# Graph network layer: edge messages, normalisation, neighbour sums and node MLP

A Trainium2 kernel in Tile, and a series of changes to it. Each change is traced through the code, then its result is given.

edges_main walks NG groups of up to four 128-edge tiles as a software pipeline: it gathers node rows, runs the edge MLP on the tensor engine, and adds one-hot segment sums into a per-piece SBUF accumulator acc. When a piece closes, mid_chunk turns its nodes into x1d, htab and the fp16 high and low halves in h2, sliced by tick between other work. The same loop counts edges into blocks cnt[b]; early() and again() already multiply finished h2 tiles by byte-wide blocks, note the number of tiles done in XB[b] and store the partial sum in part[b]. agg_main multiplies the remaining h2 tiles from XB[b] to NT, takes in the partial sums and runs the output MLP. The framework derives semaphores from tile accesses, PSUM accumulation groups are marked by start and stop, and an on-chip verdict selects a general fallback path.

## The inputs

The reference program's inputs, by name, type and shape:

~~~text
x: float32 [6250, 128]
src: int32 [200000]
dst: int32 [200000]
edge_attr_64: float32 [200000, 64]
edge_weight: float32 [200000]
L0_gnn_We1: float32 [64, 128]
L0_gnn_be1: float32 [128]
L0_gnn_We2: float32 [128, 128]
L0_gnn_be2: float32 [128]
L0_gnn_Wt: float32 [1, 128]
L0_gnn_bt: float32 [128]
L0_gnn_Wn1: float32 [256, 128]
L0_gnn_bn1: float32 [128]
L0_gnn_Wn2: float32 [128, 128]
L0_gnn_bn2: float32 [128]
L1_gnn_W1: float32 [128, 128]
L1_gnn_b1: float32 [128]
L1_gnn_W2: float32 [128, 128]
L1_gnn_b2: float32 [128]
~~~

## The kernel

This version passes the check below. Parts that the changes do not touch are left out, as marked.

~~~python
import math
from contextlib import ExitStack
import concourse.bass as bass
import concourse.tile as tile
from concourse import mybir
F32 = mybir.dt.float32
F16 = mybir.dt.float16
I32 = mybir.dt.int32
U8 = mybir.dt.uint8
AF = mybir.ActivationFunctionType
OP = mybir.AluOpType
AX = mybir.AxisListType
PSUM = bass.MemoryType.PSUM
DRAM = bass.MemoryType.DRAM
P = 128
GT = 4
LD = 2
EPS = 1e-5
CLAMPED = "clamped to this range on chip"
SE, SW = 192, 384
LC = 200
STEP = 7
MOST = 255
KEEP = 0.85
CAP = 10
MORE = 2
STOP = 8
FIRST, UNTIL, EVERY = 0.35, 0.55, 1
EARLY = 300
CUTS = (0.2, 0.3, 0.38, 0.45, 0.5, 0.55, 0.59, 0.63, 0.67, 0.71, 0.745, 0.78, 0.81, 0.84, 0.87, 0.9,
        0.925, 0.95, 0.98)
CUTS_B = (0.35, 0.6, 0.8, 0.93)
Z = 4.5
def spread_of(m, z=Z):
    return m * (1.0 - 1.0 / (9 * m) + z / (3.0 * math.sqrt(m))) ** 3
class Piece:
    def __init__(self, lo, hi, groups, wmax):
        self.lo, self.hi, self.groups, self.wmax = lo, hi, groups, wmax
        self.next_lo = None
# ... lines 40 to 121 left out
    def reach(self, t, n):
        return int(math.ceil(self.span(t, n))) + 1
# ... lines 124 to 196 left out
def build(tc, a, out, n_nodes, n_edges):
    nc = tc.nc
    pl = Plan(n_nodes, n_edges)
    NT = (n_nodes + P - 1) // P
    NTF = n_nodes // P
    NREM = n_nodes - NTF * P
    ET, NG, NA, NBG, TA = pl.ET, pl.NG, pl.NA, pl.NBG, pl.TA
    EPAD = ET * P
    NR = pl.NR
    groups = pl.groups
    WMAX, AW = pl.wmax, pl.awmax
    SEG = pl.NRP // P
    NLC = (ET + LC - 1) // LC
    NRUN = [len(r) for r in pl.runs]
    NC = (n_nodes + 511) // 512
    NBL = len(pl.blocks)
    HB = (NT + 1) // 2
    ONE = 512 // NT
    with ExitStack() as ctx:
        consts = ctx.enter_context(tc.tile_pool(name="consts", bufs=1))
        dram = ctx.enter_context(tc.tile_pool(name="dram", bufs=1, space=DRAM))
        gtab = dram.tile([n_nodes, 3 * 64], F32, name="gtab")
        htab = dram.tile([n_nodes, 2 * P], F16, name="htab")
        x1d = dram.tile([n_nodes, P], F32, name="x1d")
        wide = [SE if i < pl.NE else SW for i in range(NBL)]
        cnt = [dram.tile([P, NT * wide[i]], F16 if i < pl.NE else U8, name=f"cnt{i}") for i in range(NBL)]
        part = [dram.tile([P, SW], F32, name=f"part{i}") for i in range(NBL)]
        XB = [0] * NBL
        srcT = consts.tile([P, ET], I32, name="srcT")
        def cload(name, shape):
            t = consts.tile(shape, F32, name=name)
            nc.sync.dma_start(t, a[name])
            return t
        def row_ap(ap, off, parts, n):
            return bass.AP(tensor=ap.tensor, offset=ap.offset + off, ap=[[0, parts], [1, n]])
        def cbcast(name):
            t = consts.tile([P, P], F32, name=name + "_b")
            nc.sync.dma_start(t, row_ap(a[name], 0, P, P))
            return t
        def ccol(name):
            t = consts.tile([P, 1], F32, name=name + "_c")
# ... lines 238 to 240 left out
        wn1a = consts.tile([P, P], F32, name="wn1a")
        nc.sync.dma_start(wn1a, a["Wn1"][0:P, :])
        bn1 = cbcast("bn1")
        NI = max(512, NT * AW)
        iotah = consts.tile([P, NI], F16, name="iotah")
        iotapf = consts.tile([P, 1], F32, name="iotapf")
        ident = consts.tile([P, P], F32, name="ident")
        identh = consts.tile([P, P], F16, name="identh")
        onesh = consts.tile([P, P], F16, name="onesh")
        dl = consts.tile([P, ET], F16, name="dl")
        dl2 = consts.tile([P, ET], F16, name="dl2")
        key = consts.tile([P, TA], F32, name="key")
        key2 = consts.tile([P, TA], F16, name="key2")
        basei = consts.tile([1, NR], I32, name="basei")
        bad = consts.tile([P, 12 + NLC], F32, name="bad")
        flagi = consts.tile([1, 1], I32, name="flagi")
        mx = consts.tile([P, sum(NRUN)], F32, name="mx")
        mn = consts.tile([P, 2 * NLC + 2], F32, name="mn")
        keep = consts.tile([P, 1], F32, name="keep")
        most = consts.tile([1, NT], F32, name="most")
# ... lines 261 to 263 left out
        def lead(bp):
            cuts = [0] + list(range(NG, NR, 400)) + [NR]
            wid = max(b - a for a, b in zip(cuts[:-1], cuts[1:]))
            for c0, c1 in zip(cuts[:-1], cuts[1:]):
                n = c1 - c0
                rr = bp.tile([1, 2, wid], F32, name="rr")
                sg = bp.tile([1, 2, wid], I32, name="sg")
# ... lines 271 to 278 left out
                rel = bp.tile([1, wid], F32, name="rel")[:, 0:n]
# ... lines 280 to 292 left out
            v = bp.tile([P, 3, SEG], I32, name="sv", bufs=1)
            q = bp.tile([P, 4, SEG], F32, name="sq", bufs=1)
# ... lines 295 to 300 left out
            f = bp.tile([P, 2, SEG], F32, name="sf", bufs=1)
# ... lines 302 to 305 left out
            o = bp.tile([P, 4, SEG], F32, name="so", bufs=1)
# ... lines 307 to 311 left out
        def keys(bp, c):
            t0, t1 = c * LC, min((c + 1) * LC, ET)
            n, m = t1 - t0, max(0, min(t1, TA) - t0)
            b3 = bp.tile([P, 3, LC], I32, name="b3")
# ... lines 316 to 318 left out
            d = bp.tile([P, LC], I32, name="dd")
# ... lines 320 to 322 left out
            if m:
                rw = bp.tile([P, LC], F32, name="rw")
# ... lines 325 to 333 left out
            ai = bp.tile([P, LC], I32, name="ai")
# ... lines 335 to 346 left out
            f = bp.tile([P, LC], F32, name="d3")
            nc.vector.tensor_sub(f[:, 0:m], d[:, 0:m], b3[:, 2, 0:m])
            yield 1
            eq = bp.tile([P, LC], F16, name="eq")
# ... lines 351 to 359 left out
        def fits(bp, t0, t1):
            r = 0
            for i, d in enumerate((dl, dl2)):
                for u, n, _ in pl.runs[i]:
                    if t0 <= u < t1:
                        v = d[:, u:u + n]
                        if u + 1 == ET:
                            v = bp.tile([P, 1], F32, name="dlast")
# ... lines 368 to 376 left out
        def verdict(bp, bps):
            lim = bp.tile([P, sum(NRUN)], F32, name="lim")
            nc.sync.dma_start(lim, row_ap(a["lim_rows"], 0, P, sum(NRUN)))
            yield 1
            yield 1
            nc.vector.tensor_sub(mx, mx, lim)
            nc.vector.tensor_reduce(bad[:, 4:5], mx, AX.X, OP.max)
            yield 1
            nc.vector.tensor_reduce(bad[:, 5:6], mn, AX.X, OP.min)
            nc.vector.tensor_scalar(bad[:, 5:6], bad[:, 5:6], -1.0, None, op0=OP.mult)
            yield 1
            nc.vector.tensor_reduce(bad[0:1, 6:7], most, AX.X, OP.max)
            nc.vector.tensor_scalar(bad[0:1, 6:7], bad[0:1, 6:7], float(-MOST), None, op0=OP.add)
            m0 = bp.tile([P, 1], F32, name="m0")
            nc.vector.tensor_reduce(m0, bad, AX.X, OP.max)
            yield 1
            pm = bps.tile([1, P], F32, name="pm", tag="o1")
            nc.tensor.transpose(pm, m0, ident)
            yield 1
            m1 = bp.tile([1, 1], F32, name="m1")
            nc.vector.tensor_reduce(m1, pm, AX.X, OP.max)
            m3 = bp.tile([1, 1], F32, name="m3")
            nc.vector.tensor_scalar(m3, m1, 0.0, None, op0=OP.is_gt)
            nc.vector.tensor_copy(flagi, m3)
        def stats(pool, x4, k, mv, rows=P):
            st = pool.tile([P, 4, 6], F32, name="stat")
            for j in range(k):
                nc.vector.bn_stats(st[:rows, j], x4[:rows, j])
                nc.vector.bn_aggr(mv[:rows, j], st[:rows, j])
        def normal(h4, x4, k, rs, nm, o, rows=P):
            for j in range(k):
                nc.scalar.activation(h4[:rows, j], x4[:rows, j], AF.Relu,
                                     bias=nm[:rows, o + j:o + j + 1], scale=rs[:rows, o + j:o + j + 1])
        def node_chunks(a0, a1):
            res, s = [], a0
            while s < a1:
                if s == NTF:
                    res.append((s, 1, NREM))
                    s += 1
                else:
                    k = min(4, min(a1, NTF) - s)
                    res.append((s, k, P))
                    s += k
            return res
        def rows_of(ap, s, k, rows):
            if rows == P:
                return ap[s * P:(s + k) * P, :].rearrange("(j p) c -> p j c", p=P)
            return ap[s * P:s * P + rows, :].rearrange("(j p) c -> p j c", j=1)
        def nodes_in(wp, pp, hv):
# ... lines 426 to 433 left out
            g4s = [wp.tile([P, 4, 192], F32, name=f"g4{i}", bufs=1) for i in range(4)]
            def fetch(b):
                for s, k, rows in b:
                    x4 = wp.tile([P, 4, P], F32, name="x4", bufs=nch)
                    nc.sync.dma_start(x4[:rows, :k], rows_of(a["x"], s, k, rows))
                    xs[s] = x4
            def roots(b, mv):
                k, rows = 4 * (len(b) - 1) + b[-1][1], b[0][2]
                v, w, y, u, nm = (wp.tile([P, 8], F32, name=f"nt{i}")[:rows, :k] for i in range(5))
# ... lines 443 to 459 left out
            def moments(b, mv):
                st = wp.tile([P, 8, 6], F32, name="st8")
# ... lines 462 to 471 left out
            def norms():
                prev = iter(())
                for b in batches + [None]:
                    if b is not None:
                        mv = wp.tile([P, 8, 2], F32, name="mv")
# ... lines 477 to 497 left out
            def turn(s, k, rows):
                pt[s] = pp.tile([P, 4, P], F32, name="pt")
                for j in range(k):
                    nc.tensor.transpose(pt[s][:, j, :rows], hv[:rows, s + j], ident[:rows, :rows])
            def copy(s, k, rows):
                hT[s] = wp.tile([P, 4, P], F32, name="hT")
                nc.scalar.activation(hT[s][:, :k, :rows], pt[s][:, :k, :rows], AF.Copy)
            def prod(s, k, rows):
                pg[s] = pp.tile([P, 4, P], F32, name="pg")
                for j in range(k):
                    nc.tensor.matmul(pg[s][:rows, j], hT[s][:, j, :rows], wn1a, start=True, stop=True)
            def store(s, k, rows):
                g4 = g4s[s // 4 % 4]
                nc.vector.tensor_add(g4[:rows, :k, 0:P], pg[s][:rows, :k],
                                     bn1[:rows, None, :].to_broadcast([rows, k, P]))
                nc.sync.dma_start(rows_of(gtab, s, k, rows), g4[:rows, :k])
# ... lines 514 to 522 left out
            for c in range(nch + 3):
# ... lines 524 to 533 left out
                yield 1
        def gather(dst, tab, idx):
            nc.gpsimd.indirect_dma_start(
                out=dst, out_offset=None, in_=tab,
                in_offset=bass.IndirectOffsetOnAxis(ap=idx, axis=0))
        def onehot(dst, w, cols, at=0):
# ... lines 540 to 551 left out
        def add_h(x4, s, k, rows, h2):
            h = h2[:, s:s + k].rearrange("p j a c -> p j (a c)").bitcast(F32)
            nc.vector.tensor_add(x4[:rows, :k], x4[:rows, :k], h[:rows])
        def mid_chunk(wp, pp, get, s, k, rows, h2, tag, q, x4=None):
            hl = h2[:, s:s + k]
            if x4 is None:
                x4 = wp.tile([P, 4, P], F32, name="xm")
                nc.sync.dma_start(x4[:rows, :k], rows_of(a["x"], s, k, rows))
                yield "d"
                yield "d"
                yield "v"
                add_h(x4, s, k, rows, h2)
            st = wp.tile([P, 4, 6], F32, name="stm")
            mv = wp.tile([P, 4, 2], F32, name="mvm")
            for j0 in range(0, k, 2):
                j1 = min(j0 + 2, k)
                yield "p"
                pn = pp.tile([P, 2, P], F32, name="pn", tag=tag)
                for j in range(j0, j1):
                    c = (s + j) * P
                    nc.tensor.matmul(pn[:rows, j - j0], get(0, c, rows), wn2, start=True, stop=False)
                    nc.tensor.matmul(pn[:rows, j - j0], get(1, c, rows)[0:1], bn2r, start=False, stop=True)
                nc.vector.tensor_add(x4[:rows, j0:j1], pn[:rows, :j1 - j0], x4[:rows, j0:j1])
            q.dma_start(rows_of(x1d, s, k, rows), x4[:rows, :k])
            for j in range(k):
                yield "v"
                nc.vector.bn_stats(st[:rows, j], x4[:rows, j])
            for j in range(k):
                yield "v"
                nc.vector.bn_aggr(mv[:rows, j], st[:rows, j])
            y, nm = (wp.tile([P, 4], F32, name=f"nm{i}") for i in range(2))
            v, u = (wp.tile([P, 4], F32, name=f"nv{i}") for i in range(2))
            yield "v"
            for _ in newton(*(t[:rows, :k] for t in (v, y, u, nm)), mv[:rows, :k]):
                yield "v"
            h4 = wp.tile([P, 4, P], F32, name="h4b")
            for j in range(k):
                yield "a"
                nc.scalar.activation(h4[:rows, j], x4[:rows, j], AF.Relu,
                                     bias=nm[:rows, j:j + 1], scale=y[:rows, j:j + 1])
            yield "v"
            nc.vector.tensor_copy(hl[:rows, :, 0], h4[:rows, :k])
            yield "v"
            nc.vector.tensor_sub(hl[:rows, :, 1], h4[:rows, :k], hl[:rows, :, 0])
            q.dma_start(rows_of(htab, s, k, rows),
                        hl[:rows].rearrange("p j a c -> p j (a c)"))
            c, e = max(s * P, pl.blo[pl.NE]), (s + k - 1) * P + rows
            if c < e:
                yield "v"
                nc.vector.tensor_reduce(most[:, s:s + 1], get(1, c, e - c)[0:1], AX.X, OP.max)
        def out_chunk(wp, pp, cols, s, k, rows, h2, xt=None):
            n = (k - 1) * P + rows
            if xt is None:
                x4 = wp.tile([P, 4, P], F32, name="xo")
                nc.sync.dma_start(x4[:rows, :k], rows_of(x1d, s, k, rows))
            else:
                x4 = xt[1][:, s - xt[0]:s - xt[0] + k]
            pt = pp.tile([P, 4, P], F32, name="pt3", tag="o1")
            for j in range(k):
                for i in range(2):
                    nc.tensor.matmul(pt[:, j, :rows], h2[:rows, s + j, i], identh[:rows, :rows],
                                     start=(i == 0), stop=(i == 1))
            yield k * 0.107
            v = wp.tile([P, 4 * P], F32, name="v")
            nc.vector.tensor_add(v[:, :n], pt.rearrange("p j c -> p (j c)")[:, :n], cols)
            yield 0.01
            p = pp.tile([P, 4 * P], F32, name="pu", tag="o1")
            nc.tensor.matmul(p[:, :n], w1, v[:, :n], start=True, stop=True)
            yield k * 0.213
            u = wp.tile([P, 4 * P], F32, name="u")
            nc.scalar.activation(u[:, :n], p[:, :n], AF.Relu, bias=b1, scale=1.0)
            yield 0.01
            q = pp.tile([P, 4, P], F32, name="pq", tag="o1")
# ... lines 625 to 627 left out
            y = wp.tile([P, 4, P], F32, name="y")
            nc.vector.tensor_add(y[:rows, :k], q[:rows, :k],
                                 b2[:rows, None, :].to_broadcast([rows, k, P]))
            y2 = wp.tile([P, 4, P], F32, name="y2")
# ... lines 632 to 639 left out
        DVE, ACT = mybir.EngineType.DVE, mybir.EngineType.Activation
        def edges_main(h2, late):
            with ExitStack() as c2:
                lp = c2.enter_context(tc.tile_pool(name="eload", bufs=2))
                gp = c2.enter_context(tc.tile_pool(name="egath", bufs=7))
                wp = c2.enter_context(tc.tile_pool(name="ework", bufs=2))
                ap = c2.enter_context(tc.tile_pool(name="eacc", bufs=3))
                mp = c2.enter_context(tc.tile_pool(name="emid", bufs=2))
                pA = c2.enter_context(tc.tile_pool(name="epA", bufs=1, space=PSUM))
                pK = c2.enter_context(tc.tile_pool(name="epK", bufs=1, space=PSUM))
# ... lines 650 to 654 left out
                def ready_piece(i):
                    p = pl.p0[i]
                    k = pl.p0[i - 1].hi - p.lo if i else 0
                    t = ap.tile([P, 2, asz], F32, name="acc")
                    cur["next"] = t
                    for part in range(2):
                        for c in range(k, p.hi - p.lo, 256):
                            e = min(c + 256, p.hi - p.lo)
                            clear.append(lambda part=part, c=c, e=e: nc.vector.memset(t[:, part, c:e], 0.0))
                def open_piece(i):
                    while clear:
                        clear.pop(0)()
                    p, t = pl.p0[i], cur["next"]
                    if i:
                        q, old = pl.p0[i - 1], cur["acc"]
                        k = q.hi - p.lo
                        nc.vector.tensor_copy(t[:, :, 0:k], old[:, :, p.lo - q.lo:p.lo - q.lo + k])
                    cur.update(i=i, acc=t)
                def close_piece():
                    p, t = pl.p0[cur["i"]], cur["acc"]
                    get = lambda r, c, n: t[:, r, c - p.lo:c - p.lo + n]
                    for s, k, rows in node_chunks(p.lo // P, p.next_lo // P):
                        todo.append((get, s, k, rows))
                def load(L):
                    c0, c1 = L * LD * GT * P, min((L + 1) * LD * GT * P, EPAD)
                    e = lp.tile([64, LD * GT * P], F32, name="ea")
                    nc.sync.dma_start(e[:, 0:c1 - c0], a["eaT"][:, c0:c1])
                    tb = lp.tile([P, LD * GT * P], F32, name="tb")
                    nc.sync.dma_start(tb[:, 0:c1 - c0], row_ap(a["ew"], c0, P, c1 - c0))
                    ld[L] = (e, tb)
                def fetch(g):
                    t0, k, w = groups[g]
                    G4 = gp.tile([P, GT, 192], F32, name="G4")
# ... lines 688 to 690 left out
                def gate(g):
# ... lines 692 to 695 left out
                    d["tw"] = wp.tile([P, GT * P], F32, name="tw")
                    nc.scalar.activation(d["tw"][:, :n], tb[:, o:o + n], AF.Sigmoid, bias=bt, scale=wtc)
                def first(g):
# ... lines 699 to 702 left out
                    d["p1"] = pA.tile([P, GT * P], F32, name="p1", tag="p1")
                    nc.tensor.matmul(d["p1"][:, :n], we1, e[:, o:o + n], start=True, stop=True)
                def relu1(g):
                    d = st[g]
                    n = d["n"]
                    d["r1"] = wp.tile([P, GT * P], F32, name="r1")
                    nc.scalar.activation(d["r1"][:, :n], d["p1"][:, :n], AF.Relu, bias=be1, scale=1.0)
                def second(g):
                    d = st[g]
                    n = d["n"]
                    p = pA.tile([P, GT * P], F32, name="pb2")
                    nc.tensor.matmul(p[:, :n], we2, d["r1"][:, :n], start=True, stop=True)
                    d["ef"] = wp.tile([P, GT * P], F32, name="ef")
# ... lines 716 to 724 left out
                banks = [pK.tile([P, 512], F32, name=f"pk{i}") for i in range(4)]
                turn = {"at": 0}
                LAST = int(UNTIL * NG)
# ... lines 728 to 739 left out
                def one_hots(g):
# ... lines 741 to 744 left out
                    for t in range(t0, t0 + k):
                        w = tile_of[t][4]
                        n = NT * w
                        R = wp.tile([P, NI], F16, name="R", bufs=8)
# ... lines 749 to 751 left out
                    if tile_of[t0 + k - 1][1] >= pl.ND - 1:
                        C = wp.tile([P, GT, NT], F16, name="C", bufs=3)
# ... lines 754 to 757 left out
                def count(g, j):
                    if not 0 <= g < NG or j >= groups[g][1] or groups[g][0] + j >= TA:
                        return
                    t = groups[g][0] + j
                    b, gi, t0, n, w, o = tile_of[t]
                    R = hot[t][0]
                    obs[t] = st[g]["G4"][:, j, P:192].bitcast(F16)
                    dense = gi >= pl.ND
                    if b != kst["b"]:
                        kst.update(b=b, blk=blk_of(b), i=0)
                    xm = NT if w <= ONE else HB
                    parts = [(0, xm)] + ([(xm, NT)] if xm < NT else [])
                    if t == t0:
                        kst["ps"] = [ring() for _ in parts]
                    ps = kst["ps"]
                    last = t == t0 + n - 1
                    for c, (x0, x1) in enumerate(parts):
                        nc.tensor.matmul(ps[c][:, :(x1 - x0) * w], obs[t], R[:, x0 * w:x1 * w],
                                         start=(t == t0), stop=(last and not (dense and t == t0)))
                        if dense and t == t0:
                            nc.tensor.matmul(
                                ps[c][:, :(x1 - x0) * w].rearrange("p (x w) -> p x w", w=w)[:, :, 0],
                                obs[t - 1], hot[t - 1][1][:, x0:x1], start=False, stop=last)
                    hot.pop(t - 8, None)
                    obs.pop(t - 8, None)
                    if not last:
                        return
                    blk = kst["blk"]
                    if dense:
                        if kst["i"] % 4 == 0:
                            k = min(4, len(pl.blocks[b]) - kst["i"])
                            kst["regs"] = regs(ACT, pl.o_a + gi, k, SW - AW)
                        v = kst["regs"][kst["i"] % 4]
                        kst["i"] += 1
                        at = bass.ds(v, w)
                    else:
                        kst["i"] += 1
                        at = slice(o, o + w)
                    for (x0, x1), q in zip(parts, ps):
                        nc.scalar.activation(
                            blk[:, x0:x1, at], q[:, :(x1 - x0) * w].rearrange("p (x w) -> p x w", w=w), AF.Copy)
                    if kst["i"] == len(pl.blocks[b]):
                        for c in range(8):
                            stores.append((b, blk, NT * c // 8, NT * (c + 1) // 8))
                stores = []
                def store():
                    if stores:
                        b, blk, x0, x1 = stores.pop(0)
                        nc.sync.dma_start(cnt[b][:, x0 * wide[b]:x1 * wide[b]],
                                          blk[:, x0:x1].rearrange("p x w -> p (x w)"))
                def ready():
                    return min([c[2] for c in active] + [c[1] for c in todo] + [pl.p0[cur["i"]].lo // P])
                def early():
                    for b in range(pl.NE, NBL):
                        while b >= kst["b"] or any(x[0] == b for x in stores):
                            yield 0
                        xe = min(ready(), (LAST - cur["g"] - 4) // EVERY)
                        if xe < 4:
                            return
                        p = banks[3][:, 0:SW]
                        prev = None
                        for x in range(xe + 1):
                            if x < xe:
                                if x % 4 == 0:
                                    n = min(4, xe - x)
                                    u = wp.tile([P, 4, SW], U8, name="eu")
                                    nc.sync.dma_start(u[:, 0:n].rearrange("p x w -> p (x w)"),
                                                      cnt[b][:, x * SW:(x + n) * SW])
                                    if x == 0:
                                        yield 1
                                f = wp.tile([P, SW], F16, name="ef16")
                                if x % 2:
                                    nc.vector.tensor_copy(f, u[:, x % 4])
                                else:
                                    nc.scalar.activation(f, u[:, x % 4], AF.Copy)
                            if prev is not None:
                                for i in range(2):
                                    nc.tensor.matmul(p, h2[:, x - 1, i], prev, start=(x == 1 and i == 0),
                                                     stop=(x == xe and i == 1))
                            prev = f
                            yield 1
                        t = wp.tile([P, SW], F32, name="part")
                        nc.scalar.activation(t, p, AF.Copy)
                        nc.sync.dma_start(part[b], t)
                        XB[b] = xe
                def again():
                    n = MORE * SW
                    slots = []
                    for r in raws[1:]:
                        for o in range(0, NT * SW - 3 * n + 1, 3 * n):
                            slots.append((r[:, o:o + n].rearrange("p (x w) -> p x w", w=SW),
                                          r[:, o + n:o + 3 * n].bitcast(F16).rearrange("p (x w) -> p x w", w=SW)))
                    plan = []
                    def ahead():
                        for b in range(pl.NE, NBL):
                            if XB[b]:
                                continue
                            if cur["last"]:
                                return
                            x1 = min(ready(), NTF)
                            for x in range(0, x1, MORE):
                                yield b, x, min(x + MORE, x1), x1
                    src = ahead()
                    LA, LW = len(slots) - 2, 2
                    k, p = 0, None
                    while True:
                        while len(plan) < k + LA:
                            c = next(src, None)
                            if c is None:
                                break
                            plan.append(c)
                            b, x0, x1, _ = c
                            t, _ = slots[(len(plan) - 1) % len(slots)]
                            nc.sync.dma_start(t[:, 0:x1 - x0].rearrange("p x w -> p (x w)"),
                                              cnt[b][:, x0 * SW:x1 * SW])
                            if len(plan) > LA:
                                break
                        for i in ([k + LW] if k else range(LW + 1)):
                            if i < len(plan):
                                b, x0, x1, _ = plan[i]
                                t, f = slots[i % len(slots)]
                                m = (x1 - x0 + 1) // 2
                                nc.vector.tensor_copy(f[:, 0:m], t[:, 0:m])
                                if x1 - x0 > m:
                                    nc.scalar.activation(f[:, m:x1 - x0], t[:, m:x1 - x0], AF.Copy)
                        if k == len(plan):
                            return
                        b, x0, x1, xe = plan[k]
                        if x0 == 0:
                            p = banks[b % 2][:, 0:SW]
                        f = slots[k % len(slots)][1]
                        for x in range(x0, x1):
                            for i in range(2):
                                nc.tensor.matmul(p, h2[:, x, i], f[:, x - x0], start=(x == 0 and i == 0),
                                                 stop=(x + 1 == xe and i == 1))
                        XB[b] = x1
                        k += 1
                        if x1 == xe:
                            t = wp.tile([P, SW], F32, name="part")
                            nc.scalar.activation(t, p, AF.Copy)
                            nc.sync.dma_start(part[b], t)
                        yield x1 == xe
                def mix(g, j0):
                    if not 0 <= g < NG:
                        return
                    d = st[g]
                    if j0 == 0:
                        d["pz"] = pA.tile([P, GT, P], F32, name="pz")
                    for j in range(j0, min(j0 + 2, d["k"])):
                        nc.tensor.matmul(d["pz"][:, j], d["ef"][:, j * P:(j + 1) * P], wn1b,
                                         start=True, stop=True)
                def pre(g):
                    d = st[g]
                    k = d["k"]
                    d["z"] = wp.tile([P, GT, P], F32, name="z")
                    nc.vector.tensor_add(d["z"][:, :k], d["pz"][:, :k], d["G4"][:, :k, 0:P])
                def act(g):
                    d = st[g]
                    k = d["k"]
                    d["hi"] = wp.tile([P, GT, P], F16, name="hi")
                    nc.scalar.activation(d["hi"][:, :k], d["z"][:, :k], AF.Relu)
                def low(g):
                    d = st[g]
                    k = d["k"]
                    d["lo"] = wp.tile([P, GT, P], F16, name="lo")
                    nc.vector.scalar_tensor_tensor(d["lo"][:, :k], d["z"][:, :k], 0.0, d["hi"][:, :k],
                                                   op0=OP.max, op1=OP.subtract)
                def sel(g):
                    d = st[g]
                    k, w = d["k"], d["w"]
                    d["S"] = wp.tile([P, GT, WMAX], F16, name="S")
                    onehot(d["S"][:, :k, :w], w, dl[:, d["t0"]:d["t0"] + k])
                def seg(g):
                    d = st[g]
                    k, w = d["k"], d["w"]
                    p = pA.tile([P, 2, WMAX], F32, name="ps", tag="ps")
# ... lines 934 to 942 left out
                def put(g):
# ... lines 944 to 950 left out
                    nc.vector.tensor_add(acc[:, :, bass.ds(v, w)], acc[:, :, bass.ds(v, w)],
                                         p[:, :, :w])
                    if g + 4 == pc.groups[1] and g + 4 < NG:
                        ready_piece(cur["i"] + 1)
                    if g + 1 == pc.groups[1]:
                        close_piece()
                        if g + 1 < NG:
                            open_piece(cur["i"] + 1)
                def run(f, g):
                    if 0 <= g < NG:
                        f(g)
                active, held = [], {}
                def hold():
                    p = pl.p0[-1]
                    for s, k, rows in node_chunks(p.lo // P, p.next_lo // P)[-2:]:
                        t = mp.tile([P, k, P], F32, name=f"xl{s}", bufs=1)
                        nc.sync.dma_start(t[:rows], rows_of(a["x"], s, k, rows))
                        held[s] = (t, s, k, rows)
                def tick(kinds, most=1):
                    if clear and "v" in kinds:
                        clear.pop(0)()
                        return True
                    while len(active) < most and todo:
                        c = todo.pop(0)
                        it = mid_chunk(mp, pA, *c, h2, "ps", nc.sync, held.get(c[1], (None,))[0])
                        active.append([it, next(it), c[1], (c[2] + 1) // 2])
                    for c in active:
                        if c[1] in kinds:
                            c[3] -= c[1] == "p"
                            c[1] = next(c[0], None)
                            if c[1] is None:
                                active.remove(c)
                            return True
                    return False
                more, whole, soon = None, True, early()
# ... lines 986 to 989 left out
                for g in range(NG + 5):
                    cur.update(end=g >= NG, last=g >= NG + 2, g=g)
                    most = 1 if groups[min(g, NG - 1)][0] < TA else 2
                    if g % LD == 0 and (g // LD + 1) * LD < NG:
                        load(g // LD + 1)
                    run(fetch, g)
# ... lines 996 to 1015 left out
                    count(g - 3, 2)
                    if FIRST * NG < g < G3 and g % EVERY == 0:
                        next(soon, 0)
                    if (g - 4) * GT > TA and not stores and g < NG - STOP:
                        more = more or again()
                        whole = next(more, True)
                    mix(g - 2, 0)
# ... lines 1023 to 1027 left out
                    run(seg, g - 3)
                    if g == NG - 12:
                        for i in range(FIRSTS):
                            nc.sync.dma_start(places[i], cnt[0][:, i * STEP * SE:(i + 1) * STEP * SE].bitcast(U8))
                    if g == NG - 6:
                        hold()
                    if g == NG - 2:
                        for c in held.values():
                            add_h(*c, h2)
                    if g >= NG and not whole:
                        whole = next(more, True)
                    next(late, None)
                    store()
                while stores:
                    store()
                for _ in late:
                    pass
                n = 0
                while todo or active or clear:
                    if not active:
                        tick("dvap", 4)
                    for _ in range(len(active)):
                        c = active[0]
                        if tick("dvap", 4) and c in active:
                            active.append(active.pop(0))
                    n += 1
                    if n % 3 == 0 and not whole and not todo and all(c[3] <= 0 for c in active):
                        whole = next(more, True)
                while not whole:
                    whole = next(more, True)
        def agg_main(h2):
            with ExitStack() as c2:
                GB = 9
                LA, LW = len(places), 4
                fp = c2.enter_context(tc.tile_pool(name="afull", bufs=LW + 2))
                gp = c2.enter_context(tc.tile_pool(name="agath", bufs=GB))
                wp = c2.enter_context(tc.tile_pool(name="awork", bufs=2))
                cp = c2.enter_context(tc.tile_pool(name="aacc", bufs=1))
                pK = c2.enter_context(tc.tile_pool(name="apK", bufs=2, space=PSUM))
                pD = c2.enter_context(tc.tile_pool(name="apD", bufs=2, space=PSUM))
                pO = c2.enter_context(tc.tile_pool(name="apO", bufs=3, space=PSUM))
                c2.enter_context(tc.manual_schedule())
                todo, active = [], []
                acca = cp.tile([P, pl.CA + SW], F32, name="acca")
                accb = [cp.tile([P, p.hi - p.lo], F32, name=f"accb{i}") for i, p in enumerate(pl.pb)]
                zeros = cp.tile([P, SW], F32, name="zeros")
                s = pl.pb[0].lo // P
                xt = (s, cp.tile([P, NT - s, P], F32, name="xt"))
# ... lines 1076 to 1094 left out
                def finish_b():
# ... lines 1096 to 1106 left out
                    else:
                        emit(p.lo, accb[i], p.lo, p.next_lo)
                steps = [(b, x0, min(x0 + STEP, NT)) for b in range(NBL) for x0 in range(XB[b], NT, STEP)]
                counts, bytes8, parts = {}, {}, {}
                def load(i):
                    if i >= len(steps):
                        return
                    b, x0, x1 = steps[i]
                    w = wide[b]
                    t = places[i % LA]
                    if b < pl.NE:
                        t = t.bitcast(F16)
                    (counts if b < pl.NE else bytes8)[i] = t.rearrange("p (x w) -> p x w", w=w)
                    if i >= FIRSTS:
                        nc.sync.dma_start(t[:, 0:(x1 - x0) * w], cnt[b][:, x0 * w:x1 * w])
                def load_part(b):
                    if b < NBL and XB[b]:
                        parts[b] = cp.tile([P, SW], F32, name="cp", bufs=3)
                        nc.sync.dma_start(parts[b], part[b])
                def widen(i):
                    if i not in bytes8:
                        return
                    t, n = bytes8.pop(i), steps[i][2] - steps[i][1]
                    f = counts[i] = fp.tile([P, STEP, SW], F16, name="cf")
                    m = (4 * n + 3) // 7
                    nc.vector.tensor_copy(f[:, 0:m], t[:, 0:m])
                    if m < n:
                        nc.scalar.activation(f[:, m:n], t[:, m:n], AF.Copy)
                gb = {}
                def pool_load(g):
                    t0, k, w = pl.bgroups[g]
                    H4 = gp.tile([P, GT, 2, P], F16, name="H4")
# ... lines 1139 to 1141 left out
                def pool_mm(g):
                    t0, k, w = pl.bgroups[g]
                    H4 = gb.pop(g)
                    S = wp.tile([P, GT, WMAX], F16, name="S2")
                    onehot(S[:, :k, :w], w, dl2[:, t0:t0 + k])
                    p = pD.tile([P, WMAX], F32, name="pa")
# ... lines 1148 to 1191 left out
                def side(most=1):
                    while len(active) < most and todo:
                        c = todo.pop(0)
                        active.append(out_chunk(wp, pO, *c, h2, xt if c[1] >= xt[0] else None))
                    spent = 0.0
                    for it in list(active):
                        t = next(it, None)
                        if t is None:
                            active.remove(it)
                        spent += t or 0.0
                    return spent
                TG, LAG = 4.0, 9.0
                now, pg, mm, pt = 0.0, 0, 0, 0
                for i in range(LA):
                    load(i)
                sp = verdict(cp, pO)
                while pg < min(NBG, GB):
                    pool_load(pg)
                    pg += 1
# ... lines 1211 to 1213 left out
                for i, (b, x0, x1) in enumerate(steps):
                    if x0 == XB[b]:
                        prev, p = p, pK.tile([P, 512], F32, name="pc")
                        load_part(b + 1)
                    t = counts.pop(i)
                    w = wide[b]
                    for x in range(x0, x1):
                        rows = P if x < NTF else NREM
                        for j in range(2):
                            nc.tensor.matmul(p[:, 0:w], h2[:rows, x, j], t[:rows, x - x0, :],
                                             start=(x == XB[b] and j == 0), stop=(x == NT - 1 and j == 1))
                    now += 2 * (x1 - x0) * w / 2400.0
                    while pt < mm:
                        pool_put(pt)
                        pt += 1
# ... lines 1229 to 1267 left out
        def spread(acc, wp, pp, t, hi, lo, deg):
            dd = wp.tile([P, NC], F32, name="dd")
            di = wp.tile([P, 1], I32, name="di")
            nc.sync.dma_start(di, a["dstT"][:, bass.ds(t, 1)])
            df = wp.tile([P, 1], F32, name="df")
# ... lines 1273 to 1275 left out
            for c in range(NC):
                s = wp.tile([P, 512], F16, name="fs", bufs=2)
                nc.vector.tensor_scalar(s, iotah[:, 0:512], dd[:, c:c + 1], None, op0=OP.is_equal)
                p = pp.tile([P, 512], F32, name="fp", bufs=2)
# ... lines 1280 to 1283 left out
                if deg:
                    p2 = pp.tile([P, 512], F32, name="fp2", bufs=2)
# ... lines 1286 to 1288 left out
        def edges_general(acc):
            with tc.tile_pool(name="fw", bufs=1) as wp, \
                    tc.tile_pool(name="fpp", bufs=1, space=PSUM) as pp:
                nc.vector.memset(acc, 0.0)
                with tc.For_i(0, ET, 1) as t:
                    ix = wp.tile([P, 1], I32, name="ix")
                    nc.sync.dma_start(ix, a["srcT"][:, bass.ds(t, 1)])
                    G = wp.tile([P, 192], F32, name="fG")
                    gather(G, gtab, ix)
                    e = wp.tile([64, P], F32, name="fe")
                    nc.sync.dma_start(e, a["eaT"][:, bass.ds(t * P, P)])
                    tb = wp.tile([P, P], F32, name="ftb")
                    tr = wp.tile([1, P], F32, name="ftr")
                    nc.sync.dma_start(tr, a["ew"][bass.ds(t * P, P)].rearrange("(o p) -> o p", o=1))
                    nc.gpsimd.partition_broadcast(tb, tr)
                    p1 = pp.tile([P, P], F32, name="f1")
                    nc.tensor.matmul(p1, we1, e, start=True, stop=True)
                    r1 = wp.tile([P, P], F32, name="fr1")
                    nc.scalar.activation(r1, p1, AF.Relu, bias=be1, scale=1.0)
                    tw = wp.tile([P, P], F32, name="ftw")
                    nc.scalar.activation(tw, tb, AF.Sigmoid, bias=bt, scale=wtc)
                    p3 = pp.tile([P, P], F32, name="f3")
                    nc.tensor.matmul(p3, we2, r1, start=True, stop=True)
                    ef = wp.tile([P, P], F32, name="fef")
                    nc.vector.scalar_tensor_tensor(ef, p3, be2, tw, op0=OP.add, op1=OP.mult)
                    p4 = pp.tile([P, P], F32, name="f4")
                    nc.tensor.matmul(p4, ef, wn1b, start=True, stop=True)
                    z = wp.tile([P, P], F32, name="fz")
                    nc.vector.tensor_add(z, p4, G[:, 0:P])
                    hi = wp.tile([P, P], F16, name="fhi")
                    nc.scalar.activation(hi, z, AF.Relu)
                    lo = wp.tile([P, P], F16, name="flo")
                    nc.vector.scalar_tensor_tensor(lo, z, 0.0, hi, op0=OP.max, op1=OP.subtract)
                    spread(acc, wp, pp, t, hi, lo, True)
        def agg_general(acc):
            with tc.tile_pool(name="gw", bufs=1) as wp, \
                    tc.tile_pool(name="gpp", bufs=1, space=PSUM) as pp:
                nc.vector.memset(acc[:, 0], 0.0)
                with tc.For_i(0, ET, 1) as t:
                    ix = wp.tile([P, 1], I32, name="ix2")
                    nc.sync.dma_start(ix, a["srcT"][:, bass.ds(t, 1)])
                    H = wp.tile([P, 2, P], F16, name="fH")
                    gather(H.rearrange("p a c -> p (a c)"), htab, ix)
                    spread(acc, wp, pp, t, H[:, 0], H[:, 1], False)
        hp = ctx.enter_context(tc.tile_pool(name="h2p", bufs=1))
        assert 2 * SE == SW
        raws = [hp.tile([P, NT * SW], U8, name=f"blk{i}") for i in range(2)]
        places = [r[:, o:o + STEP * SW] for r in raws for o in range(0, NT * SW - STEP * SW + 1, STEP * SW)]
        FIRSTS = min(len(places) // 2, NT // STEP)
        h2 = hp.tile([P, NT, 2, P], F16, name="h2")
        hv = h2.rearrange("p t a c -> p t (a c)").bitcast(F32)
        wq = consts.tile([P, 5 * P + 5], F32, name="wq")
# ... lines 1341 to 1343 left out
        bp = lc.enter_context(tc.tile_pool(name="prep", bufs=1))
        late = lead(bp)
        with ExitStack() as c2:
            wp = c2.enter_context(tc.tile_pool(name="n1", bufs=2))
            pp = c2.enter_context(tc.tile_pool(name="n1p", bufs=3, space=PSUM))
            c2.enter_context(tc.manual_schedule())
            iotai = wp.tile([P, NI], I32, name="iotai", bufs=1)
            iotap = wp.tile([P, 1], I32, name="iotap", bufs=1)
# ... lines 1352 to 1357 left out
            warm = wp.tile([P, 1], F32, name="warm", bufs=1)
# ... lines 1359 to 1365 left out
            bn2r = consts.tile([1, P], F32, name="bn2r")
# ... lines 1367 to 1382 left out
        with tc.If(flag != 0):
            with tc.tile_pool(name="facc", bufs=1) as fa:
                acc = fa.tile([P, 2, NC * 512], F32, name="facc")
                h2 = fa.tile([P, NT, 2, P], F16, name="fh2")
                for s, k, rows in node_chunks(0, NT):
                    with tc.tile_pool(name="n0", bufs=1) as wp:
                        x4 = wp.tile([P, 4, P], F32, name="x0")
                        nc.sync.dma_start(x4[:rows, :k], rows_of(a["x"], s, k, rows))
                        mv = wp.tile([P, 4, 2], F32, name="mv0")
                        stats(wp, x4, k, mv, rows)
                        v, rs, u, nm = (wp.tile([P, 4], F32, name=f"n0{i}") for i in range(4))
# ... lines 1394 to 1398 left out
                with tc.tile_pool(name="n2", bufs=2) as wp, \
                        tc.tile_pool(name="n2p", bufs=2, space=PSUM) as pp:
# ... lines 1401 to 1404 left out
                with tc.tile_pool(name="n3", bufs=2) as wp, \
                        tc.tile_pool(name="n3p", bufs=2, space=PSUM) as pp:
# ... lines 1407 to 1410 left out
N_NODES, N_EDGES = 6250, 200000
def kernel(x, src, dst, edge_attr_64, edge_weight, L0_gnn_We1, L0_gnn_be1, L0_gnn_We2, L0_gnn_be2,
# ... lines 1413 to 1424 left out
    for name, v in ins.items():
        v = np.ascontiguousarray(v)
        arrays[f"in_{name}_dram"] = v
        aps[name] = nc.dram_tensor(f"in_{name}_dram", v.shape, mybir.dt.from_np(v.dtype),
                                   kind="ExternalInput").ap()
    out = nc.dram_tensor("out_0_dram", (N_NODES, P), F32, kind="ExternalOutput").ap()
# ... lines 1431 to 1453 left out
~~~

## The check

Each version is built for the chip and then run in the instruction-level simulator with its race detector on. The run must end, and the outputs must be finite and agree with the reference within bounds. A version can fail by a data race (a PSUM bank conflict among them), a semaphore race, a deadlock, NaN or inf, wrong values, a read of memory that it has not written, or a refusal by the build. The simulator fills memory that was never written with NaN and refuses most reads of bytes that still belong to an earlier tile. Tile gives a tile its slot at its first write; tiles of one tag take their slots in the order in which the code first writes them, while other ready work may be reordered; a deadlock over slots is found when the kernel is built.

## Change 1, to the kernel above

~~~diff
--- before.py
+++ after.py
@@ -1051,10 +1051,10 @@
                         if tick("dvap", 4) and c in active:
                             active.append(active.pop(0))
                     n += 1
-                    if n % 3 == 0 and not whole and not todo and all(c[3] <= 0 for c in active):
-                        whole = next(more, True)
-                while not whole:
-                    whole = next(more, True)
+                    if n % 3 == 0 and more and not todo:
+                        next(more, None)
+                for _ in more or ():
+                    pass
         def agg_main(h2):
             with ExitStack() as c2:
                 GB = 9
@@ -1202,6 +1202,7 @@
                     return spent
                 TG, LAG = 4.0, 9.0
                 now, pg, mm, pt = 0.0, 0, 0, 0
+                load_part(0)
                 for i in range(LA):
                     load(i)
                 sp = verdict(cp, pO)
~~~

The tail of edges_main now runs again() to exhaustion, no longer stopping at a whole block or waiting on c[3], and agg_main calls load_part(0) before its loads. Two things are to be checked: whether every h2 column that the drained matmuls read is final while chunks in active are unfinished, and whether each block with nonzero XB[b] has a complete part[b] that load_part fetches once.

`ahead` fixes `x1 = min(ready(), NTF)` when it plans a block, and that block's entries read `h2[:, x, i]` only for x below x1. `ready()` is the smallest start in `active`, in `todo`, or of the open piece, and a chunk leaves `active` only after its generator has issued its h2 writes. So those columns are final, and no unfinished chunk touches them. `cur["last"]` holds from g = NG + 2, so the tail plans no new block. Interleaved pn matmuls lie in pA; by the Trainium skill's PSUM page a start clears bits in its own bank only, and each of `banks` is a whole 2 KiB bank.

`ahead` ends every block with an entry whose end is x1, and the generator returns only at `k == len(plan)` with src empty. Draining therefore reaches `x1 == xe`, which closes the group and stores part[b]. early() also stores before `XB[b] = xe`. XB[b] is at most 48 and NT is 49, so each block has exactly one step with `x0 == XB[b]`, which fetches block b + 1. load_part(0) covers block 0; its test `if b < NBL and XB[b]` makes it load nothing where XB[0] is 0.

Verdict: it passes the check.

Result: the version passed the check.

## Change 2, on top of change 1

~~~diff
--- before.py
+++ after.py
@@ -549,6 +549,12 @@
                 yield nc.vector.tensor_mul(u, u, v)
                 yield nc.vector.scalar_tensor_tensor(y, u, 1.5, y, op0=OP.add, op1=OP.mult)
             yield nc.vector.scalar_tensor_tensor(nm, mv[..., 0], -1.0, y, op0=OP.mult, op1=OP.mult)
+        def put_rows(q, tab, s, k, rows, t):
+            m = min(k, NTF - s) if rows == P else k
+            if m:
+                q.dma_start(rows_of(tab, s, m, rows), t[:rows, :m])
+            if m < k:
+                q.dma_start(rows_of(tab, NTF, 1, NREM), t[:NREM, m:k])
         def add_h(x4, s, k, rows, h2):
             h = h2[:, s:s + k].rearrange("p j a c -> p j (a c)").bitcast(F32)
             nc.vector.tensor_add(x4[:rows, :k], x4[:rows, :k], h[:rows])
@@ -572,7 +578,7 @@
                     nc.tensor.matmul(pn[:rows, j - j0], get(0, c, rows), wn2, start=True, stop=False)
                     nc.tensor.matmul(pn[:rows, j - j0], get(1, c, rows)[0:1], bn2r, start=False, stop=True)
                 nc.vector.tensor_add(x4[:rows, j0:j1], pn[:rows, :j1 - j0], x4[:rows, j0:j1])
-            q.dma_start(rows_of(x1d, s, k, rows), x4[:rows, :k])
+            put_rows(q, x1d, s, k, rows, x4)
             for j in range(k):
                 yield "v"
                 nc.vector.bn_stats(st[:rows, j], x4[:rows, j])
@@ -593,8 +599,7 @@
             nc.vector.tensor_copy(hl[:rows, :, 0], h4[:rows, :k])
             yield "v"
             nc.vector.tensor_sub(hl[:rows, :, 1], h4[:rows, :k], hl[:rows, :, 0])
-            q.dma_start(rows_of(htab, s, k, rows),
-                        hl[:rows].rearrange("p j a c -> p j (a c)"))
+            put_rows(q, htab, s, k, rows, hl.rearrange("p j a c -> p j (a c)"))
             c, e = max(s * P, pl.blo[pl.NE]), (s + k - 1) * P + rows
             if c < e:
                 yield "v"
@@ -673,7 +678,8 @@
                 def close_piece():
                     p, t = pl.p0[cur["i"]], cur["acc"]
                     get = lambda r, c, n: t[:, r, c - p.lo:c - p.lo + n]
-                    for s, k, rows in node_chunks(p.lo // P, p.next_lo // P):
+                    chunks = last_chunks() if p is pl.p0[-1] else node_chunks(p.lo // P, p.next_lo // P)
+                    for s, k, rows in chunks:
                         todo.append((get, s, k, rows))
                 def load(L):
                     c0, c1 = L * LD * GT * P, min((L + 1) * LD * GT * P, EPAD)
@@ -876,8 +882,9 @@
                             if i < len(plan):
                                 b, x0, x1, _ = plan[i]
                                 t, f = slots[i % len(slots)]
-                                m = (x1 - x0 + 1) // 2
-                                nc.vector.tensor_copy(f[:, 0:m], t[:, 0:m])
+                                m = 2 if cur["end"] else 1
+                                if m:
+                                    nc.vector.tensor_copy(f[:, 0], t[:, 0])
                                 if x1 - x0 > m:
                                     nc.scalar.activation(f[:, m:x1 - x0], t[:, m:x1 - x0], AF.Copy)
                         if k == len(plan):
@@ -960,19 +967,30 @@
                     if 0 <= g < NG:
                         f(g)
                 active, held = [], {}
+                def last_chunks():
+                    p = pl.p0[-1]
+                    c = node_chunks(p.lo // P, p.next_lo // P)
+                    if len(c) > 1 and c[-1][2] < P and c[-2][1] < 4 and p.hi >= NT * P:
+                        s, k, _ = c[-2]
+                        c[-2:] = [(s, k + 1, P)]
+                    return c
                 def hold():
-                    p = pl.p0[-1]
-                    for s, k, rows in node_chunks(p.lo // P, p.next_lo // P)[-2:]:
-                        t = mp.tile([P, k, P], F32, name=f"xl{s}", bufs=1)
-                        nc.sync.dma_start(t[:rows], rows_of(a["x"], s, k, rows))
-                        held[s] = (t, s, k, rows)
+                    s, k, rows = last_chunks()[-1]
+                    t = mp.tile([P, k, P], F32, name="xl", bufs=1)
+                    m = k if rows < P else min(k, NTF - s)
+                    if m:
+                        nc.sync.dma_start(t[:rows, :m], rows_of(a["x"], s, m, rows))
+                    if m < k:
+                        nc.vector.memset(t[:, m:k], 0.0)
+                        nc.sync.dma_start(t[:NREM, m:k], rows_of(a["x"], NTF, 1, NREM))
+                    held[s] = (t, s, m, rows), (t[:, m:k], s + m, k - m, NREM)
                 def tick(kinds, most=1):
                     if clear and "v" in kinds:
                         clear.pop(0)()
                         return True
                     while len(active) < most and todo:
                         c = todo.pop(0)
-                        it = mid_chunk(mp, pA, *c, h2, "ps", nc.sync, held.get(c[1], (None,))[0])
+                        it = mid_chunk(mp, pA, *c, h2, "ps", nc.sync, held[c[1]][0][0] if c[1] in held else None)
                         active.append([it, next(it), c[1], (c[2] + 1) // 2])
                     for c in active:
                         if c[1] in kinds:
@@ -982,7 +1000,7 @@
                                 active.remove(c)
                             return True
                     return False
-                more, whole, soon = None, True, early()
+                more, soon = None, early()
                 cur.update(g=0, last=False)
                 ready_piece(0)
                 open_piece(0)
@@ -1018,7 +1036,7 @@
                         next(soon, 0)
                     if (g - 4) * GT > TA and not stores and g < NG - STOP:
                         more = more or again()
-                        whole = next(more, True)
+                        next(more, None)
                     mix(g - 2, 0)
                     mix(g - 2, 2)
                     count(g - 3, 3)
@@ -1032,10 +1050,11 @@
                     if g == NG - 6:
                         hold()
                     if g == NG - 2:
-                        for c in held.values():
-                            add_h(*c, h2)
-                    if g >= NG and not whole:
-                        whole = next(more, True)
+                        for c in sum(held.values(), ()):
+                            if c[2]:
+                                add_h(*c, h2)
+                    if g >= NG and more:
+                        next(more, None)
                     next(late, None)
                     store()
                 while stores:
~~~

The short last node chunk may be merged into the one before through last_chunks, hold and put_rows, the byte widening in again() is split anew, and whole is dropped. Two things are to be checked: whether rows past NREM of the merged chunk hold finite values and stay out of x1d and htab, and whether every column of f that again()'s matmuls read was converted from its t.

In a merged chunk, hold() clears `t[:, m:k]` on all 128 partitions before it loads the NREM = 106 rows. ready_piece and open_piece write acc over the whole piece, which `p.hi >= NT * P` extends past column 6271. The 22 spare rows are written, and `put_rows` stores m full tiles and then `t[:NREM, m:k]`, so they enter neither table.

An entry of `plan` spans MORE = 2 node tiles, or one at the end of an odd x1. Below g = NG, m is 1: the copy widens `f[:, 0]` and the activation widens `f[:, 1:2]`. From g = NG on, `cur["end"]` makes m 2. The copy still writes `f[:, 0]` alone, and `x1 - x0 > m` is 2 > 2, so the activation is skipped and `f[:, 1]` keeps older bytes of raws[1].

Stepping pauses at g = NG - 8 with entries loaded to k + 5 and widened to k + 2, as long as `ahead` still has entries; the rest are widened from NG on. Their matmuls read `f[:, x - x0]` for both tiles. Every second tile adds stale counts to p, these go into part[b] and the neighbour sums, and the output rows of those blocks are wrong.

Verdict: it gives wrong values.

Result: the version gave wrong values.

~~~text
output 0 (6250, 128): relative error 3.784e-01 (under 2e-2 is asked for); farthest at (2614, 66): 2005.912353515625 for 24.218429565429688
~~~

## Change 3, on top of change 1

~~~diff
--- before.py
+++ after.py
@@ -549,6 +549,12 @@
                 yield nc.vector.tensor_mul(u, u, v)
                 yield nc.vector.scalar_tensor_tensor(y, u, 1.5, y, op0=OP.add, op1=OP.mult)
             yield nc.vector.scalar_tensor_tensor(nm, mv[..., 0], -1.0, y, op0=OP.mult, op1=OP.mult)
+        def put_rows(q, tab, s, k, rows, t):
+            m = min(k, NTF - s) if rows == P else k
+            if m:
+                q.dma_start(rows_of(tab, s, m, rows), t[:rows, :m])
+            if m < k:
+                q.dma_start(rows_of(tab, NTF, 1, NREM), t[:NREM, m:k])
         def add_h(x4, s, k, rows, h2):
             h = h2[:, s:s + k].rearrange("p j a c -> p j (a c)").bitcast(F32)
             nc.vector.tensor_add(x4[:rows, :k], x4[:rows, :k], h[:rows])
@@ -960,19 +966,30 @@
                     if 0 <= g < NG:
                         f(g)
                 active, held = [], {}
+                def last_chunks():
+                    p = pl.p0[-1]
+                    c = node_chunks(p.lo // P, p.next_lo // P)
+                    if len(c) > 1 and c[-1][2] < P and c[-2][1] < 4 and p.hi >= NT * P:
+                        s, k, _ = c[-2]
+                        c[-2:] = [(s, k + 1, P)]
+                    return c
                 def hold():
-                    p = pl.p0[-1]
-                    for s, k, rows in node_chunks(p.lo // P, p.next_lo // P)[-2:]:
-                        t = mp.tile([P, k, P], F32, name=f"xl{s}", bufs=1)
-                        nc.sync.dma_start(t[:rows], rows_of(a["x"], s, k, rows))
-                        held[s] = (t, s, k, rows)
+                    s, k, rows = last_chunks()[-1]
+                    t = mp.tile([P, k, P], F32, name="xl", bufs=1)
+                    m = k if rows < P else min(k, NTF - s)
+                    if m:
+                        nc.sync.dma_start(t[:rows, :m], rows_of(a["x"], s, m, rows))
+                    if m < k:
+                        nc.vector.memset(t[:, m:k], 0.0)
+                        nc.sync.dma_start(t[:NREM, m:k], rows_of(a["x"], NTF, 1, NREM))
+                    held[s] = (t, s, m, rows), (t[:, m:k], s + m, k - m, NREM)
                 def tick(kinds, most=1):
                     if clear and "v" in kinds:
                         clear.pop(0)()
                         return True
                     while len(active) < most and todo:
                         c = todo.pop(0)
-                        it = mid_chunk(mp, pA, *c, h2, "ps", nc.sync, held.get(c[1], (None,))[0])
+                        it = mid_chunk(mp, pA, *c, h2, "ps", nc.sync, held[c[1]][0][0] if c[1] in held else None)
                         active.append([it, next(it), c[1], (c[2] + 1) // 2])
                     for c in active:
                         if c[1] in kinds:
@@ -982,7 +999,7 @@
                                 active.remove(c)
                             return True
                     return False
-                more, whole, soon = None, True, early()
+                more, soon = None, early()
                 cur.update(g=0, last=False)
                 ready_piece(0)
                 open_piece(0)
@@ -1032,10 +1049,11 @@
                     if g == NG - 6:
                         hold()
                     if g == NG - 2:
-                        for c in held.values():
-                            add_h(*c, h2)
-                    if g >= NG and not whole:
-                        whole = next(more, True)
+                        for c in sum(held.values(), ()):
+                            if c[2]:
+                                add_h(*c, h2)
+                    if g >= NG and more:
+                        next(more, None)
                     next(late, None)
                     store()
                 while stores:
~~~

It defines put_rows, has hold load one tile xl sized by last_chunks, and steps again() after NG whenever more exists, while close_piece keeps its node_chunks. Two things are to be checked: whether each chunk from close_piece gets x plus h exactly once, from held or its own load, and whether again() steps between NG and the tail read only finished h2 columns.

close_piece queues chunks from node_chunks, the last being (48, 1, 106). hold() files xl under the start of `last_chunks()[-1]`. If the last two merge there, xl has k + 1 tiles under s; mid_chunk for (s, k, 128) uses `x4[:rows, :k]` of it, while 48 is no key of `held`, so that chunk loads x and calls add_h itself. Without a merge the key is 48 and the chunk before it loads its own x. Held tiles get add_h once, at g = NG - 2, and mid_chunk skips add_h when x4 is given. h2 is still the old h there: `run(seg, g - 3)` reaches group NG - 1 at g = NG + 2, before which the last piece cannot close.

From NG on, `cur["last"]` is false only at NG and NG + 1, so in this stretch `ahead` can plan a further block only there. It bounds it by `min(ready(), NTF)`, where `ready()` covers active, queued and open-piece starts; every tile below has had its h2 writes issued, and tracked accesses order the reads after them. Later steps use x1 values already fixed, and the tail drains the plan.

Verdict: it passes the check.

Result: the version passed the check.

## Change 4, on top of change 3

~~~diff
--- before.py
+++ after.py
@@ -578,7 +578,7 @@
                     nc.tensor.matmul(pn[:rows, j - j0], get(0, c, rows), wn2, start=True, stop=False)
                     nc.tensor.matmul(pn[:rows, j - j0], get(1, c, rows)[0:1], bn2r, start=False, stop=True)
                 nc.vector.tensor_add(x4[:rows, j0:j1], pn[:rows, :j1 - j0], x4[:rows, j0:j1])
-            q.dma_start(rows_of(x1d, s, k, rows), x4[:rows, :k])
+            put_rows(q, x1d, s, k, rows, x4)
             for j in range(k):
                 yield "v"
                 nc.vector.bn_stats(st[:rows, j], x4[:rows, j])
@@ -599,8 +599,7 @@
             nc.vector.tensor_copy(hl[:rows, :, 0], h4[:rows, :k])
             yield "v"
             nc.vector.tensor_sub(hl[:rows, :, 1], h4[:rows, :k], hl[:rows, :, 0])
-            q.dma_start(rows_of(htab, s, k, rows),
-                        hl[:rows].rearrange("p j a c -> p j (a c)"))
+            put_rows(q, htab, s, k, rows, hl.rearrange("p j a c -> p j (a c)"))
             c, e = max(s * P, pl.blo[pl.NE]), (s + k - 1) * P + rows
             if c < e:
                 yield "v"
@@ -679,7 +678,8 @@
                 def close_piece():
                     p, t = pl.p0[cur["i"]], cur["acc"]
                     get = lambda r, c, n: t[:, r, c - p.lo:c - p.lo + n]
-                    for s, k, rows in node_chunks(p.lo // P, p.next_lo // P):
+                    chunks = last_chunks() if p is pl.p0[-1] else node_chunks(p.lo // P, p.next_lo // P)
+                    for s, k, rows in chunks:
                         todo.append((get, s, k, rows))
                 def load(L):
                     c0, c1 = L * LD * GT * P, min((L + 1) * LD * GT * P, EPAD)
@@ -1035,7 +1035,7 @@
                         next(soon, 0)
                     if (g - 4) * GT > TA and not stores and g < NG - STOP:
                         more = more or again()
-                        whole = next(more, True)
+                        next(more, None)
                     mix(g - 2, 0)
                     mix(g - 2, 2)
                     count(g - 3, 3)
@@ -1220,7 +1220,6 @@
                     return spent
                 TG, LAG = 4.0, 9.0
                 now, pg, mm, pt = 0.0, 0, 0, 0
-                load_part(0)
                 for i in range(LA):
                     load(i)
                 sp = verdict(cp, pO)
~~~

The last piece's chunks now come from last_chunks, mid_chunk stores through put_rows, whole is dropped, and agg_main's load_part(0) call is removed. Two things are to be checked: whether parts holds an entry for every block whose XB[b] is nonzero, and whether the merged chunk's rows past NREM are initialized in xl and acc and kept out of x1d and htab.

`load_part(b + 1)` runs at the step with `x0 == XB[b]`, and `steps` starts every block at XB[b]. That value is 0 or is bounded by `ready()`, a node tile start of at most 48, so with NT = 49 each block has exactly one such step, and blocks 1 to NBL - 1 are all asked for. Block 0 needs no call: early() and `ahead` range from pl.NE, and `cnt[0][:, i * STEP * SE:(i + 1) * STEP * SE].bitcast(U8)` has the 2688 bytes of a place only when block 0 is fp16, that is, when pl.NE exceeds 0. XB[0] stays 0, so parts lacks nothing.

For a merged chunk hold() sets `t[:, m:k]` to zero on 128 partitions and then loads 106 rows over it. In acc, ready_piece clears columns from the overlap to p.hi and open_piece copies the overlap; merging requires `p.hi >= NT * P`, so column 6271 is included. `put_rows` computes m = 48 - s, stores m full tiles, then `t[:NREM, m:k]` at tile 48. Rows 106 to 127 stay in SBUF, and agg_main reads tile 48 on NREM rows.

Verdict: it passes the check.

Result: the version passed the check.

## Change 5, on top of change 3

~~~diff
--- before.py
+++ after.py
@@ -578,7 +578,7 @@
                     nc.tensor.matmul(pn[:rows, j - j0], get(0, c, rows), wn2, start=True, stop=False)
                     nc.tensor.matmul(pn[:rows, j - j0], get(1, c, rows)[0:1], bn2r, start=False, stop=True)
                 nc.vector.tensor_add(x4[:rows, j0:j1], pn[:rows, :j1 - j0], x4[:rows, j0:j1])
-            q.dma_start(rows_of(x1d, s, k, rows), x4[:rows, :k])
+            put_rows(q, x1d, s, k, rows, x4)
             for j in range(k):
                 yield "v"
                 nc.vector.bn_stats(st[:rows, j], x4[:rows, j])
@@ -599,8 +599,7 @@
             nc.vector.tensor_copy(hl[:rows, :, 0], h4[:rows, :k])
             yield "v"
             nc.vector.tensor_sub(hl[:rows, :, 1], h4[:rows, :k], hl[:rows, :, 0])
-            q.dma_start(rows_of(htab, s, k, rows),
-                        hl[:rows].rearrange("p j a c -> p j (a c)"))
+            put_rows(q, htab, s, k, rows, hl.rearrange("p j a c -> p j (a c)"))
             c, e = max(s * P, pl.blo[pl.NE]), (s + k - 1) * P + rows
             if c < e:
                 yield "v"
@@ -679,7 +678,8 @@
                 def close_piece():
                     p, t = pl.p0[cur["i"]], cur["acc"]
                     get = lambda r, c, n: t[:, r, c - p.lo:c - p.lo + n]
-                    for s, k, rows in node_chunks(p.lo // P, p.next_lo // P):
+                    chunks = last_chunks() if p is pl.p0[-1] else node_chunks(p.lo // P, p.next_lo // P)
+                    for s, k, rows in chunks:
                         todo.append((get, s, k, rows))
                 def load(L):
                     c0, c1 = L * LD * GT * P, min((L + 1) * LD * GT * P, EPAD)
@@ -1035,7 +1035,7 @@
                         next(soon, 0)
                     if (g - 4) * GT > TA and not stores and g < NG - STOP:
                         more = more or again()
-                        whole = next(more, True)
+                        next(more, None)
                     mix(g - 2, 0)
                     mix(g - 2, 2)
                     count(g - 3, 3)
~~~

The last piece's chunks now come from last_chunks, mid_chunk writes x1d and htab through put_rows, and the last use of whole goes. Two things are to be checked: whether acc, xl and h2 give the merged chunk written, finite data on all P rows it computes, and whether put_rows stores exactly the real node rows, the NREM remainder included, to both tables.

mid_chunk multiplies `get(0, c, rows)` with rows = 128 for tile 48, acc columns 6144 to 6271. Merging demands `p.hi >= NT * P`, 6272, and the piece's columns are all written: the overlap by open_piece's copy, the others by the memsets from ready_piece, which open_piece empties from `clear`. xl is zeroed on all partitions of `t[:, m:k]` before 106 rows of x are loaded. add_h reads h2 on 128 rows for the m full tiles and on `h[:rows]` with rows = 106 for tile 48. So its 22 spare rows start from zero, and hl is written by the copy before tensor_sub reads it. The merged k + 1 is at most 4, which st, mv and h4 hold.

With rows equal to P, `put_rows` takes m = min(k, 48 - s), which leaves exactly tile 48. The first store covers rows s * 128 to 6143, the second `t[:NREM, m:k]` covers 6144 to 6249, the last of 6250 nodes. Both x1d and htab take this route, with no row twice. again() reads no tile above 47, and agg_main limits tile 48 to NREM rows.

Verdict: it passes the check.

Result: the version passed the check.
